# A change to a kernel

A Trainium2 kernel in raw Bass. Each change is traced through the code before it is run; then its result is given, and at the end why.

## The inputs

The reference program's inputs, by name, type and shape:

~~~text
x: float32 [2, 512, 64, 64]
L0_conv_q_w1: float32 [256, 512]
L0_conv_q_g1: float32 [256]
L0_conv_q_b1: float32 [256]
L0_conv_q_w2: float32 [256, 256]
L0_conv_q_g2: float32 [256]
L0_conv_q_b2: float32 [256]
L0_conv_k_w1: float32 [256, 1024]
L0_conv_k_g1: float32 [256]
L0_conv_k_b1: float32 [256]
L0_conv_k_w2: float32 [256, 256]
L0_conv_k_g2: float32 [256]
L0_conv_k_b2: float32 [256]
L0_conv_v_w: float32 [256, 1024]
L0_conv_v_g: float32 [256]
L0_conv_v_b: float32 [256]
L0_conv_o_w: float32 [512, 256]
L0_conv_o_g: float32 [512]
L0_conv_o_b: float32 [512]
~~~

## The kernel

This version passes the check below. Parts that the changes do not touch are left out, as marked.

~~~python
from contextlib import ExitStack
import concourse.bass as bass
from concourse import mybir
F32 = mybir.dt.float32
F32R = mybir.dt.float32r
ALU = mybir.AluOpType
ACT = mybir.ActivationFunctionType
AX = mybir.AxisListType
P = 128
BATCH, C, HW, TC = 2, 512, 4096, 256
GROUP = 16
NC = C // P
NO = TC // P
BLK = 512
NBLK = HW // BLK
TPB = BLK // P
NT = HW // P
NJ = HW // BLK
HELD = 5
CHUNK = 1024
NCH = HW // CHUNK
PAIR = 2 * BLK
NPAIR = HW // PAIR
HALF = BLK // 2
W_COLS = TC // NPAIR
Q_STEPS = NBLK + 1
SCALE = float(TC) ** -0.5
EPS = 1e-5
# ... lines 29 to 31 left out
NWQ, NWKV = 6, 10
NW = NWQ + NWKV
RING_V, RING_S, RING_T, RING_PT, RING_CTX = 4, 2, 2, 3, 2
START = 8
def build(nc, x, w_proj, w_glob, w_out, affine, v_affine, ident_in, group_in, out):
    with ExitStack() as ctx:
        def sem(name):
            return ctx.enter_context(nc.semaphore(name))
        def sb(name, shape, dt=F32, stack=ctx):
            return stack.enter_context(nc.sbuf_tensor(name, shape, dt))
        aff = sb("aff", [P, 24])
        vaff = sb("vaff", [P, 2, TC])
        ident = sb("ident", [P, P])
        group_mean = sb("group_mean", [P, P])
        bn_part = sb("bn_part", [P, NC, NBLK, 6])
        max_part = sb("max_part", [P, NC, NBLK])
        mean_var = sb("mean_var", [P, NC, 2])
        mean_g = sb("mean_g", [P, NC])
        small = sb("small", [P, 6, NC])
        x_max = sb("x_max", [P, NC])
        rstd = sb("rstd", [P, NC])
        x_bias = sb("x_bias", [P, NC])
        e_bias = sb("e_bias", [P, NC])
        e_part = sb("e_part", [P, NC, NPAIR])
        ex_part = sb("ex_part", [P, NC, NPAIR])
        e_sum = sb("e_sum", [P, NC])
        ex_sum = sb("ex_sum", [P, NC])
        g_vec = sb("g_vec", [P, NC])
        k_bias = sb("k_bias", [P, NO])
        v_bias = sb("v_bias", [P, TC])
        blk_max = sb("blk_max", [P, NJ])
        neg_max = sb("neg_max", [P, 2])
        row_sums = sb("row_sums", [P, 2, NCH])
        row_sum = sb("row_sum", [P, 1])
        row_inv = sb("row_inv", [P, 2])
        q_raw = sb("q_raw", [P, 2, NO, P])
        q_hi = sb("q_hi", [P, 2, NO, P], F32R)
        q_lo = sb("q_lo", [P, 2, NO, P], F32R)
        x_res = sb("x_res", [P, 2, BLK])
        with ExitStack() as region:
            x_img = sb("x_img", [P, NC, HW], stack=region)
            w_raw = sb("w_raw", [P, NW, TC], stack=region)
            wq_hi = sb("wq_hi", [P, NWQ, TC], F32R, region)
            wq_lo = sb("wq_lo", [P, NWQ, TC], F32R, region)
            e_img = sb("e_img", [P, 2, PAIR], stack=region)
            wg_raw = sb("wg_raw", [P, 2 * NC, TC], stack=region)
            g_wide = sb("g_wide", [P, NC, P], stack=region)
            x_hi_odd = sb("x_hi_odd", [P, NC, BLK], F32R, region)
            x_lo_odd = sb("x_lo_odd", [P, NC, BLK], F32R, region)
        WEIGHTS_END = (NW + 2 * NWQ) * TC // (2 * TC)
        k_hi = sb("k_hi", [P, NO, HW], F32R)
        k_lo = sb("k_lo", [P, NO, HW], F32R)
        v_hl = sb("v_hl", [P, NT, 2 * TC], F32R)
        with ExitStack() as region:
            x_blk = sb("x_blk", [P, NC, BLK], F32, region)
            x_hi = sb("x_hi", [P, NC, BLK], F32R, region)
            x_lo = sb("x_lo", [P, NC, BLK], F32R, region)
            w_hi = sb("w_hi", [P, NWKV, TC], F32R, region)
            w_lo = sb("w_lo", [P, NWKV, TC], F32R, region)
            h_hi = sb("h_hi", [P, NO, BLK], F32R, region)
            h_lo = sb("h_lo", [P, NO, BLK], F32R, region)
            lin = sb("lin", [P, 2 * NO, BLK], F32, region)
            v_tmp = sb("v_tmp", [P, 2, TC], F32, region)
        scores = sb("scores", [P, HW])
        probs = sb("probs", [P, 2, CHUNK])
        pt_hi = sb("pt_hi", [P, RING_PT, BLK], F32R)
# ... lines 98 to 101 left out
        wo_lo = sb("wo_lo", [P, NO, C], F32R)
        ctx_part = sb("ctx_part", [P, TC])
        ctx_row = sb("ctx_row", [P, TC])
        y_out = sb("y_out", [P, NC, BLK])
        q_dram = nc.dram_tensor("q_scratch", (BATCH, NO, P, HW), F32, kind="Internal").ap()
        ps = ctx.enter_context(nc.psum_tensor("ps", [P, 8, BLK], F32))
        S_BANK, T_BANK, CTX_BANK, CT_BANK, O_BANK, V_BANK = 0, 2, 4, 6, 7, 4
        const_in = sem("const_in")
        img_in = [sem(f"img_in{s}") for s in range(NBLK)]
        img_ready = sem("img_ready")
        wq_in, wkv_in, wg_in, wo_in = sem("wq_in"), sem("wkv_in"), sem("wg_in"), sem("wo_in")
        wq_hi_done, wq_split, wkv_hi_done, wkv_split = (
            sem("wq_hi_done"), sem("wq_split"), sem("wkv_hi_done"), sem("wkv_split"))
        wo_hi_done, wo_split = sem("wo_hi_done"), sem("wo_split")
        first_stats, first_max, x_max_done = sem("first_stats"), sem("first_max"), sem("x_max_done")
        glob_step, rstd_ready, wv_scaled = sem("glob_step"), sem("rstd_ready"), sem("wv_scaled")
        stat_step = sem("stat_step")
        piece_in, piece_read = sem("piece_in"), sem("piece_read")
        mean_ready, var_ready = sem("mean_ready"), sem("var_ready")
        stat_mean, stat_var, ve_ready, sqrt_done = (
            sem("stat_mean"), sem("stat_var"), sem("ve_ready"), sem("sqrt_done"))
        coef_ready, e_bias_ready, e_done, ex_done, g_ready, glob_ready, glob_done = (
            sem("coef_ready"), sem("e_bias_ready"), sem("e_done"), sem("ex_done"), sem("g_ready"),
            sem("glob_ready"), sem("glob_done"))
        x_in = [sem("x_in0"), sem("x_in1")]
        x_arrived = sem("x_arrived")
        xq_norm, xkv_norm, xh_ready, xl_ready = sem("xq_norm"), sem("xkv_norm"), sem("xh_ready"), sem("xl_ready")
        q1_ready, q2_ready, k1_ready, k2_ready = sem("q1_ready"), sem("q2_ready"), sem("k1_ready"), sem("k2_ready")
        q1_out, q2_out, k1_out, k2_out = sem("q1_out"), sem("q2_out"), sem("k1_out"), sem("k2_out")
        h_hi_done, h_split, k_hi_done, k_split = sem("h_hi_done"), sem("h_split"), sem("k_hi_done"), sem("k_split")
        v_ready, v_read, v_hi_done, v_split = (
# ... lines 133 to 146 left out
        def key_cols(j):
            return slice(j * BLK, (j + 1) * BLK)
        HALVES = (slice(0, HALF), slice(HALF, BLK))
        def q_half(b, n, h):
            return b * (4 * NBLK) + n * 2 + h
        def kv_half(b, blk, h):
            return b * (4 * NBLK) + 2 * NBLK + blk * 2 + h
        def results(b, n, oc):
            return b * (NBLK * NO) + n * NO + oc
        @block.gpsimd
        def _(pool):
            for s in (xl_ready, q1_ready, q2_ready, q1_out, q2_out, h_split, k_split, v_read, v_split,
                      q_stored, scores_ready, scores_copied, max_ready, probs_ready, tposed, pt_split,
                      pv_done, inv_ready, part_ready, ctx_ready, ct_ready, ct_split, o_ready, o_relu, y_ready,
                      piece_read, e_done, ex_done, k1_out, k2_out,
                      *y_stored):
                pool.sem_inc(s, START)
            def add_residual(g, co):
                pool.wait_ge(o_relu, START + g * NC + co + 1)
                pool.wait_ge(x_res_in[co % 2], g * (16 * NC // 2) + 16 * (co // 2) + 16)
                nc.gpsimd.tensor_tensor(y_out[:, co], y_out[:, co], x_res[:, co % 2], ALU.add)\
                    .then_inc(y_ready, 1)
            def normalise(b, blk, h):
                pool.wait_ge(x_in[h], b * (16 * (NBLK - 1)) + blk * 16)
                pool.sem_inc(x_arrived, 1)
                cols = slice(h * HALF, (h + 1) * HALF)
                for c in range(NC):
                    last = nc.gpsimd.tensor_scalar(x_blk[:, c, cols], x_blk[:, c, cols], rstd[:, c:c + 1],
                                                   x_bias[:, c:c + 1], ALU.mult, ALU.add)
                last.then_inc(xkv_norm, 1)
            def h_low(b, n):
                for oc in range(NO):
                    pool.wait_ge(h_hi_done, 2 * results(b, 0, 0) + n * NO + oc + 1)
                    nc.gpsimd.tensor_tensor(h_lo[:, oc], lin[:, oc], h_hi[:, oc].bitcast(F32), ALU.subtract)\
                        .then_inc(h_split, 1)
            def q_weights_low(b):
                pool.wait_ge(wq_hi_done, b + 1)
                nc.gpsimd.tensor_tensor(wq_lo[:], w_raw[:, 0:NWQ], wq_hi[:].bitcast(F32), ALU.subtract)\
                    .then_inc(wq_split, 1)
            def scale_values_weights(b, pair):
                pool.wait_ge(wkv_in, b * 16 + 16)
                cols = bass.ds(pair * W_COLS, W_COLS)
                weights = w_raw[:, NWQ + WV:NWQ + WV + NC, cols]
                nc.gpsimd.tensor_tensor(weights, weights, vaff[:, 0:1, cols].broadcast_to([P, NC, W_COLS]), ALU.mult)\
                    .then_inc(wv_scaled, 1)
            def kv_weights_low(b, pair):
                cols = bass.ds(pair * W_COLS, W_COLS)
                pool.wait_ge(wkv_hi_done, b * NPAIR + pair + 1)
                nc.gpsimd.tensor_tensor(w_lo[:, :, cols], w_raw[:, NWQ:, cols], w_hi[:, :, cols].bitcast(F32),
                                        ALU.subtract).then_inc(wkv_split, 1)
            def image(b, more_images):
                h_low(b, 0)
# ... lines 199 to 210 left out
                pool.wait_ge(wo_hi_done, b + 1)
                nc.gpsimd.tensor_tensor(wo_lo[:], x_res[:], wo_hi[:].bitcast(F32), ALU.subtract).then_inc(wo_split, 1)
                with pool.Fori(0, NBLK - 1) as blk:
                    for co in range(NC):
# ... lines 215 to 225 left out
        def _(sp):
            def load_block(b, n):
                sp.dma_start(x_img[:, :, key_cols(n)], x[bass.ds(b, 1), :, :, key_cols(n)]
                             .rearrange("b c p n -> p (b c) n")).then_inc(img_in[n], 16)
            def load_weights(rows, done):
                sp.dma_start(w_raw[:, rows], w_proj.rearrange("(r p) o -> p r o", p=P)[:, rows]).then_inc(done, 16)
            def load_q_weights(b):
                sp.wait_ge(pv_done, START + b * (NT * NJ) - (NJ - -(-WEIGHTS_END // TPB)))
                load_weights(slice(0, NWQ), wq_in)
                load_block(b, 2)
                load_block(b, 3)
            def load_rest(b):
                sp.wait_ge(pv_done, START + b * (NT * NJ))
                load_weights(slice(NWQ, NW), wkv_in)
                for n in range(4, NBLK):
                    load_block(b, n)
                sp.dma_start(wg_raw[:], w_glob.rearrange("(r p) o -> p r o", p=P)).then_inc(wg_in, 16)
            def arrived(b, blocks):
                for n in blocks:
                    sp.wait_ge(img_in[n], b * 16 + 16)
                    sp.sem_inc(img_ready, 1)
            def load_half(b, blk, h):
                sp.dma_start(x_blk[:, :, h * HALF:(h + 1) * HALF],
                             x[bass.ds(b, 1), :, :, bass.ds(blk * BLK + h * HALF, HALF)]
                             .rearrange("b c p n -> p (b c) n")).then_inc(x_in[h], 16)
            def store_q(b, n):
                for oc in range(NO):
                    sp.wait_ge(q2_out, START + results(b, n, oc) + 1)
                    sp.dma_start(q_dram[bass.ds(b, 1), oc, :, bass.ds(n * BLK, BLK)]
                                 .rearrange("b p n -> p (b n)"), lin[:, NO + oc, :]).then_inc(q_stored, 16)
            def load_q(b, tile, slot):
                sp.dma_start(q_raw[:, slot], q_dram[bass.ds(b, 1), :, :, bass.ds(tile * P, P)]
                             .rearrange("b o p n -> p (b o) n")).then_inc(q_in[slot], 16)
            def load_res(b, blk, co):
                sp.dma_start(x_res[:, co % 2], x[bass.ds(b, 1), co, :, bass.ds(blk * BLK, BLK)]
                             .rearrange("b p n -> p (b n)")).then_inc(x_res_in[co % 2], 16)
            def load_piece(b, blk, c):
                sp.dma_start(x_res[:, 0], x[1:][bass.ds(b, 1), c, :, bass.ds(blk * BLK, BLK)]
                             .rearrange("b p n -> p (b n)")).then_inc(piece_in, 16)
# ... lines 265 to 315 left out
            sp.dma_start(aff[:], affine).then_inc(const_in, 16)
            sp.dma_start(vaff[:], v_affine).then_inc(const_in, 16)
            sp.dma_start(ident[:], ident_in).then_inc(const_in, 16)
            sp.dma_start(group_mean[:], group_in).then_inc(const_in, 16)
# ... lines 320 to 330 left out
        def _(act):
            def q_weights_high(b):
                act.wait_ge(wq_in, b * 16 + 16)
                nc.scalar.copy(wq_hi[:], w_raw[:, 0:NWQ]).then_inc(wq_hi_done, 1)
            def deviation(b):
                act.wait_ge(ve_ready, b + 1)
                nc.scalar.activation(small[:, 1], small[:, 0], ACT.Sqrt).then_inc(sqrt_done, 1)
            def x_high_block(b, n, hi, parts=(slice(0, BLK),)):
                act.wait_ge(xq_norm, b * Q_STEPS + n + 1)
                act.wait_ge(q1_ready, START + results(b, n, 0) - 2 * NO)
                for part in parts:
                    nc.scalar.copy(hi[:, :, part], x_blk[:, :, part]).then_inc(xh_ready, 2 // len(parts))
            def x_high_half(b, blk, h):
                act.wait_ge(xkv_norm, b * (2 * (NBLK - 1)) + 2 * (blk - 1) + h + 1)
                act.wait_ge(v_ready, (b * NBLK + blk) * TPB - TPB + 2 * (h + 1))
                cols = slice(h * HALF, (h + 1) * HALF)
                nc.scalar.copy(x_hi[:, :, cols], x_blk[:, :, cols]).then_inc(xh_ready, 1)
            def relu(bank, ready, out_sem, count, gain, bias):
                act.wait_ge(ready, count)
                nc.scalar.activation(lin[:, bank], ps[:, bank], ACT.Relu, bias=bias, scale=gain).then_inc(out_sem, 1)
            def finish_q1(b, n):
                act.wait_ge(h_split, START + 2 * results(b, 0, 0) + n * NO)
                for oc in range(NO):
                    relu(oc, q1_ready, q1_out, START + results(b, n, oc) + 1, aff[:, QG1 + oc:QG1 + oc + 1],
                         aff[:, QB1 + oc:QB1 + oc + 1])
            def finish_q2(b, n):
                act.wait_ge(q_stored, START + 16 * results(b, n, 0))
                for oc in range(NO):
                    relu(NO + oc, q2_ready, q2_out, START + results(b, n, oc) + 1, aff[:, QG2 + oc:QG2 + oc + 1],
                         aff[:, QB2 + oc:QB2 + oc + 1])
            def finish_k1(b, n):
                for oc in range(NO):
                    relu(oc, k1_ready, k1_out, results(b, n, oc) + 1, aff[:, KG1 + oc:KG1 + oc + 1],
                         k_bias[:, oc:oc + 1])
            def finish_k2(b, n):
                act.wait_ge(q_stored, START + b * (16 * NO * NBLK) + 16 * NO * NBLK)
                act.wait_ge(k_split, START + results(b, n, 0))
                for oc in range(NO):
                    relu(NO + oc, k2_ready, k2_out, results(b, n, oc) + 1, aff[:, KG2 + oc:KG2 + oc + 1],
                         aff[:, KB2 + oc:KB2 + oc + 1])
            def global_exp(b, pair, chunks):
                for c in chunks:
                    act.wait_ge(ex_done, START + (b * NPAIR + pair) * NC + c - 1)
                    nc.scalar.activation(e_img[:, c % 2], x_img[:, c, bass.ds(pair * PAIR, PAIR)], ACT.Exp,
                                         bias=e_bias[:, c:c + 1], scale=rstd[:, c:c + 1],
                                         accum_out=e_part[:, c, bass.ds(pair, 1)]).then_inc(e_done, 1)
            def kv_weights_high(b, pair):
                act.wait_ge(wv_scaled, b * NPAIR + pair + 1)
                cols = bass.ds(pair * W_COLS, W_COLS)
                nc.scalar.copy(w_hi[:, :, cols], w_raw[:, NWQ:, cols]).then_inc(wkv_hi_done, 1)
            def kv_block(b, blk, last):
                finish_k1(b, blk)
                if last:
                    q_high(0, b * (NT // 2), b * (NJ * NT))
                    q_high(1, b * (NT // 2), b * (NJ * NT))
                else:
                    for h in range(2):
                        x_high_half(b, blk + 1, h)
                finish_k2(b, blk)
            def q_high(slot, pair, scored):
                act.wait_ge(q_in[slot], pair * 16 + 16)
                act.wait_ge(scores_ready, START + scored)
                nc.scalar.copy(q_hi[:, slot], q_raw[:, slot]).then_inc(q_hi_done, 1)
            def exponential(t, parity, c):
                if c == 0:
                    act.wait_ge(max_ready, START + t + 1)
                    act.wait_ge(inv_ready, START + t - 1)
                act.wait_ge(tposed, START + t * (2 * NCH) + 2 * c - 2)
                nc.scalar.activation(probs[:, c % 2], scores[:, c * CHUNK:(c + 1) * CHUNK], ACT.Exp,
                                     bias=neg_max[:, parity:parity + 1],
                                     accum_out=row_sums[:, parity, c:c + 1]).then_inc(probs_ready, 1)
            def pt_high(t, j):
                act.wait_ge(tposed, START + t * NJ + j + 1)
                act.wait_ge(pv_done, START + t * NJ + j + 1 - (2 if j < 2 else RING_PT))
                nc.scalar.copy(pt_hi[:, j % RING_PT], ps[:, T_BANK + j % RING_T]).then_inc(pt_hi_done, 1)
            def ctx_part_out(t, parity):
                act.wait_ge(pv_done, START + t * NJ + NJ)
                act.wait_ge(inv_ready, START + t + 1)
                act.wait_ge(ctx_ready, START + t)
                nc.scalar.activation(ctx_part[:], ps[:, CTX_BANK + parity, TC:2 * TC], ACT.Copy,
                                     scale=row_inv[:, parity:parity + 1]).then_inc(part_ready, 1)
            def ct_high(t, y0, i):
                act.wait_ge(ct_ready, START + t + 1)
                if i == 0:
                    act.wait_ge(o_ready, START + y0)
                nc.scalar.copy(ct_hi[:, :, i * P:(i + 1) * P], ps[:, CT_BANK, 0:TC].rearrange("p (o n) -> p o n", o=NO))\
                    .then_inc(ct_hi_done, 1)
            def project_out(g, co):
                act.wait_ge(o_ready, START + g * NC + co + 1)
                act.wait_ge(y_stored[co], START + g * 16)
                nc.scalar.activation(y_out[:, co], ps[:, O_BANK - co % 2], ACT.Relu,
                                     bias=aff[:, OB + co:OB + co + 1], scale=aff[:, OG + co:OG + co + 1])\
                    .then_inc(o_relu, 1)
            def attend(b, blk, last, more_images):
                g = b * NBLK + blk
                for i in range(TPB):
# ... lines 427 to 429 left out
                        pt_high(t, j)
                        if j in (1, 3):
                            exponential(t, i % 2, 2 + j // 2)
                        if i > 0 and j == 2:
                            ctx_part_out(t - 1, (i - 1) % 2)
                        if i > 0 and j == 4:
                            ct_high(t - 1, g * NC, i - 1)
                        if j == 5 and (not last or i < TPB - 2):
                            q_high(i % 2, g * (TPB // 2) + i // 2 + 1, t * NJ + NJ)
                    if i == TPB - 1:
                        if last and more_images:
                            q_weights_high(b + 1)
                            deviation(b + 1)
                        ctx_part_out(t, i % 2)
                        ct_high(t, g * NC, i)
                    if i == TPB - 1:
                        project_out(g, 0)
                        if last and more_images:
                            x_high_block(b + 1, 0, x_hi, HALVES)
                        project_out(g, 1)
                    if more:
                        exponential(t + 1, (i + 1) % 2, 0)
                        exponential(t + 1, (i + 1) % 2, 1)
                project_out(g, 2)
                project_out(g, 3)
                if last and more_images:
                    x_high_block(b + 1, 1, x_hi_odd)
            def image(b, more_images):
                act.wait_ge(y_stored[0], START + b * (16 * NBLK))
                finish_q1(b, 0)
                act.wait_ge(e_bias_ready, b + 1)
# ... lines 461 to 504 left out
        def _(pe):
            def three(out_ap, terms, done):
                n = len(terms)
                for k, (w, m) in enumerate(terms):
                    last = nc.tensor.matmul(out_ap, w, m, start=(k == 0), stop=(k == n - 1))
                last.then_inc(done, 1)
            def linear(bank, w_hi, w_lo, row, chunks, oc, hi, lo, done):
                cols = slice(oc * P, (oc + 1) * P)
                terms = []
                for c in range(chunks):
                    terms += [(w_hi[:, row + c, cols], hi[:, c]), (w_lo[:, row + c, cols], hi[:, c]),
                              (w_hi[:, row + c, cols], lo[:, c])]
                three(ps[:, bank], terms, done)
            def q1(b, n, hi, lo):
                pe.wait_ge(xl_ready, START + q_half(b, n, 1) + 1)
                for oc in range(NO):
                    pe.wait_ge(q1_out, START + results(b, n, oc) + 1 - NO)
                    linear(oc, wq_hi, wq_lo, WQ1, NC, oc, hi, lo, q1_ready)
            def q2(b, n):
                pe.wait_ge(h_split, START + 2 * results(b, 0, 0) + n * NO + NO)
                for oc in range(NO):
                    pe.wait_ge(q2_out, START + results(b, n, oc) + 1 - NO)
                    linear(NO + oc, wq_hi, wq_lo, WQ2, NO, oc, h_hi, h_lo, q2_ready)
# ... lines 528 to 540 left out
            def values(g, u):
                pe.wait_ge(v_read, START + g * TPB + u + 1 - RING_V)
                cols = slice(u * P, (u + 1) * P)
                terms = []
                for c in range(NC):
                    terms += [(x_hi[:, c, cols], w_hi[:, WV + c]), (x_hi[:, c, cols], w_lo[:, WV + c]),
                              (x_lo[:, c, cols], w_hi[:, WV + c])]
                three(ps[:, V_BANK + u % RING_V, 0:TC], terms, v_ready)
            def score(t, slot, j):
                pe.wait_ge(scores_copied, START + t * NJ + j + 1 - RING_S)
                terms = []
                for c in range(NO):
                    terms += [(q_hi[:, slot, c], k_hi[:, c, key_cols(j)]), (q_hi[:, slot, c], k_lo[:, c, key_cols(j)]),
                              (q_lo[:, slot, c], k_hi[:, c, key_cols(j)])]
                three(ps[:, S_BANK + j % RING_S], terms, scores_ready)
            def turn(t, j):
                if j % 2 == 0:
                    pe.wait_ge(probs_ready, START + t * NCH + j // 2 + 1)
                pe.wait_ge(pt_split, START + t * NJ + j + 1 - RING_T)
                for k in range(BLK // P):
                    at = (j % 2) * BLK + k * P
                    last = nc.tensor.transpose(ps[:, T_BANK + j % RING_T, k * P:(k + 1) * P],
                                               probs[:, (j // 2) % 2, at:at + P], ident[:])
                last.then_inc(tposed, 1)
            def context(t, parity, j):
                if j == 0:
                    pe.wait_ge(ctx_ready, START + t + 1 - RING_CTX)
                pe.wait_ge(pt_split, START + t * NJ + j + 1)
                bank = ps[:, CTX_BANK + parity]
                for k in range(BLK // P):
                    m = j * (BLK // P) + k
                    cols = slice(k * P, (k + 1) * P)
                    nc.tensor.matmul(bank, pt_hi[:, j % RING_PT, cols], v_hl[:, m], start=(m == 0), stop=False)
                    last = nc.tensor.matmul(bank[:, 0:TC], pt_lo[:, j % RING_PT, cols], v_hl[:, m, 0:TC],
                                            start=False, stop=(m == NT - 1))
                last.then_inc(pv_done, 1)
            def turn_context(t, y0, i):
                pe.wait_ge(ctx_ready, START + t + 1)
                pe.wait_ge(ct_split, START + t)
                if i == 0:
                    pe.wait_ge(o_relu, START + y0)
                for c in range(NO):
                    last = nc.tensor.transpose(ps[:, CT_BANK, c * P:(c + 1) * P], ctx_row[:, c * P:(c + 1) * P], ident[:])
                last.then_inc(ct_ready, 1)
            def project_out(g, co):
                if co == 0:
                    pe.wait_ge(ct_split, START + g * TPB + TPB)
                pe.wait_ge(o_relu, START + g * NC + (co - 1 if co >= 2 else 0))
                cols = slice(co * P, (co + 1) * P)
                terms = []
                for c in range(NO):
                    terms += [(wo_hi[:, c, cols], ct_hi[:, c]), (wo_lo[:, c, cols], ct_hi[:, c]),
                              (wo_hi[:, c, cols], ct_lo[:, c])]
                three(ps[:, O_BANK - co % 2], terms, o_ready)
# ... lines 595 to 631 left out
            def group_means(b):
                pe.wait_ge(stat_mean, b + 1)
                pe.wait_ge(scores_copied, START + b * (NT * NJ))
                nc.tensor.matmul(ps[:, S_BANK, 0:NC], group_mean[:], small[:, 2], start=True, stop=True)\
                    .then_inc(mean_ready, 1)
            def group_variances(b):
                pe.wait_ge(stat_var, b + 1)
                nc.tensor.matmul(ps[:, S_BANK, 0:NC], group_mean[:], small[:, 3], start=True, stop=True)\
                    .then_inc(var_ready, 1)
            def image(b, more_images):
# ... lines 642 to 654 left out
                for oc in range(NO):
                    for c in range(NC):
                        nc.tensor.matmul(ps[:, 7, 8 + oc:9 + oc], wg_raw[:, c, oc * P:(oc + 1) * P], g_vec[:, c:c + 1],
                                         start=(c == 0), stop=(c == NC - 1))
                for c in range(NC):
                    last = nc.tensor.matmul(ps[:, 6, 0:TC], g_wide[:, c], wg_raw[:, NC + c], start=(c == 0),
                                            stop=(c == NC - 1))
                last.then_inc(glob_ready, 1)
# ... lines 663 to 669 left out
                    score(b * NT, 0, j)
                with pe.Fori(0, NBLK - 1) as blk:
                    attend(b, blk, False, more_images)
                attend(b, NBLK - 1, True, more_images)
            pe.wait_ge(const_in, 64)
            group_means(0)
            group_variances(0)
            with pe.Fori(0, BATCH - 1) as b:
                image(b, True)
            image(BATCH - 1, False)
        @block.vector
        def _(dve):
            def x_normalise(b, n, source):
                dve.wait_ge(xl_ready, START + q_half(b, n, 0))
                for c in range(NC):
                    last = nc.vector.tensor_scalar(x_blk[:, c], source(c), rstd[:, c:c + 1], x_bias[:, c:c + 1],
                                                   ALU.mult, ALU.add)
                last.then_inc(xq_norm, 1)
            def x_low_block(b, n, hi, lo, parts=(slice(0, BLK),)):
                for k, part in enumerate(parts):
                    dve.wait_ge(xh_ready, q_half(b, n, 0) + 2 * (k + 1) // len(parts))
                    nc.vector.tensor_tensor(lo[:, :, part], x_blk[:, :, part], hi[:, :, part].bitcast(F32),
                                            ALU.subtract).then_inc(xl_ready, 2 // len(parts))
            def x_low_half(b, blk, h):
                dve.wait_ge(xh_ready, kv_half(b, blk, h) + 1)
                cols = slice(h * HALF, (h + 1) * HALF)
                nc.vector.tensor_tensor(x_lo[:, :, cols], x_blk[:, :, cols], x_hi[:, :, cols].bitcast(F32),
                                        ALU.subtract).then_inc(xl_ready, 1)
            def q1_high(b, n):
                dve.wait_ge(q2_ready, START + results(b, n, 0))
                for oc in range(NO):
                    dve.wait_ge(q1_out, START + results(b, n, oc) + 1)
                    nc.vector.tensor_copy(h_hi[:, oc], lin[:, oc]).then_inc(h_hi_done, 1)
            def q1_low(b, n):
                for oc in range(NO):
                    dve.wait_ge(h_hi_done, 2 * results(b, 0, 0) + n * NO + oc + 1)
                    nc.vector.tensor_tensor(h_lo[:, oc], lin[:, oc], h_hi[:, oc].bitcast(F32), ALU.subtract)\
                        .then_inc(h_split, 1)
            def k1_high(b, blk):
                for oc in range(NO):
                    dve.wait_ge(k1_out, START + results(b, blk, oc) + 1)
                    nc.vector.tensor_copy(h_hi[:, oc], lin[:, oc]).then_inc(h_hi_done, 1)
            def split_k(b, blk, oc):
                cols = bass.ds(blk * BLK, BLK)
                dve.wait_ge(k2_out, START + results(b, blk, oc) + 1)
                nc.vector.tensor_copy(k_hi[:, oc, cols], lin[:, NO + oc]).then_inc(k_hi_done, 1)
                dve.wait_ge(k_hi_done, results(b, blk, oc) + 1)
                nc.vector.tensor_tensor(k_lo[:, oc, cols], lin[:, NO + oc], k_hi[:, oc, cols].bitcast(F32),
                                        ALU.subtract).then_inc(k_split, 1)
            def v_parts(blk, u):
                m = blk * TPB + u
                return v_hl[:, bass.ds(m, 2), 0:TC], v_hl[:, bass.ds(m, 2), TC:2 * TC]
            def v_add(g, u):
                n = g * TPB + u
                dve.wait_ge(v_ready, n + 2)
                dve.wait_ge(v_split, START + n)
                nc.vector.tensor_tensor(v_tmp[:], ps[:, V_BANK + u:V_BANK + u + 2, 0:TC],
                                        v_bias[:].rearrange("p (a c) -> p a c", a=1).broadcast_to([P, 2, TC]), ALU.add)\
                    .then_inc(v_read, 2)
            def v_high(g, blk, u):
                dve.wait_ge(v_read, START + g * TPB + u + 2)
                nc.vector.tensor_scalar(v_parts(blk, u)[0], v_tmp[:], 0.0, None, ALU.max).then_inc(v_hi_done, 2)
            def v_low(g, blk, u):
                dve.wait_ge(v_hi_done, g * TPB + u + 2)
                hi, lo = v_parts(blk, u)
                nc.vector.scalar_tensor_tensor(out=lo, in0=v_tmp[:], scalar=0.0, in1=hi.bitcast(F32), op0=ALU.max,
                                               op1=ALU.subtract).then_inc(v_split, 2)
            def kv_block(b, blk, last):
                g = b * NBLK + blk
# ... lines 739 to 754 left out
            def global_sum(b, pair, chunks):
                for c in chunks:
                    dve.wait_ge(e_done, START + (b * NPAIR + pair) * NC + c + 1)
                    nc.vector.scalar_tensor_tensor(out=e_img[:, c % 2], in0=e_img[:, c % 2], scalar=1.0,
                                                   in1=x_img[:, c, bass.ds(pair * PAIR, PAIR)], op0=ALU.mult,
                                                   op1=ALU.mult, accum_out=ex_part[:, c, bass.ds(pair, 1)])\
                        .then_inc(ex_done, 1)
            def piece_stats(b, blk, c):
                dve.wait_ge(piece_in, (b * NBLK + blk) * (16 * TPB) + 16 * c + 16)
                nc.vector.tensor_reduce(max_part[:, c, bass.ds(blk, 1)], x_res[:, 0], AX.X, ALU.max)
                nc.vector.bn_stats(bn_part[:, c, bass.ds(blk, 1)].rearrange("p a s -> p (a s)"), x_res[:, 0])\
                    .then_inc(piece_read, 1)
            def copy_scores(t, j):
                if j % 2 == 0:
                    dve.wait_ge(probs_ready, START + (t - 1) * NCH + j // 2 + 1)
                if j == 0:
                    dve.wait_ge(max_ready, START + t)
                dve.wait_ge(scores_ready, START + t * NJ + j + 1)
                nc.vector.tensor_scalar(scores[:, key_cols(j)], ps[:, S_BANK + j % RING_S], SCALE, None, ALU.mult,
                                        ALU.max, accum_out=blk_max[:, j:j + 1]).then_inc(scores_copied, 1)
            def row_max(t, parity):
                dve.wait_ge(scores_copied, START + t * NJ + NJ)
                nc.vector.tensor_reduce(neg_max[:, parity:parity + 1], blk_max[:], AX.X, ALU.max, negate=True)\
                    .then_inc(max_ready, 1)
            def pt_low(t, j):
                dve.wait_ge(pt_hi_done, t * NJ + j + 1)
                nc.vector.tensor_tensor(pt_lo[:, j % RING_PT], ps[:, T_BANK + j % RING_T],
                                        pt_hi[:, j % RING_PT].bitcast(F32), ALU.subtract).then_inc(pt_split, 1)
            def row_inverse(t, parity):
                dve.wait_ge(probs_ready, START + t * NCH + NCH)
                dve.wait_ge(inv_ready, START + t)
                nc.vector.tensor_reduce(row_sum[:], row_sums[:, parity], AX.X, ALU.add).then_inc(sum_done, 1)
                dve.wait_ge(sum_done, t + 1)
                dve.wait_ge(part_ready, START + t - 1)
                nc.vector.reciprocal(row_inv[:, parity:parity + 1], row_sum[:]).then_inc(inv_ready, 1)
            def finish_context(t, parity):
                dve.wait_ge(part_ready, START + t + 1)
                dve.wait_ge(ct_ready, START + t)
                nc.vector.scalar_tensor_tensor(out=ctx_row[:], in0=ps[:, CTX_BANK + parity, 0:TC],
                                               scalar=row_inv[:, parity:parity + 1], in1=ctx_part[:],
                                               op0=ALU.mult, op1=ALU.add).then_inc(ctx_ready, 1)
            def ct_low(t, i):
                dve.wait_ge(ct_hi_done, t + 1)
                nc.vector.tensor_tensor(ct_lo[:, :, i * P:(i + 1) * P],
                                        ps[:, CT_BANK, 0:TC].rearrange("p (o n) -> p o n", o=NO),
                                        ct_hi[:, :, i * P:(i + 1) * P].bitcast(F32), ALU.subtract).then_inc(ct_split, 1)
            def q_low(t, slot):
                dve.wait_ge(q_hi_done, t + 1)
                nc.vector.tensor_tensor(q_lo[:, slot], q_raw[:, slot], q_hi[:, slot].bitcast(F32), ALU.subtract)\
                    .then_inc(q_split, 1)
            def attend(b, blk, last, more_images):
                g = b * NBLK + blk
                for i in range(TPB):
# ... lines 808 to 832 left out
                            q_low(t + 2, i % 2)
                    if own:
                        finish_context(t, i % 2)
                        if more:
                            copy_scores(t + 1, HELD)
                        ct_low(t, i)
                        if last and more_images:
                            coefficients(b + 1)
                            exp_bias(b + 1)
                            first_blocks(b + 1, lambda: None)
                        if more:
                            for j in range(HELD + 1, NJ):
                                copy_scores(t + 1, j)
                            row_max(t + 1, (i + 1) % 2)
            STAT_STEPS, GLOB_STEPS = 8, 6
            def link(b, done, steps, n, ins):
                ins.then_inc(done, 1)
                dve.wait_ge(done, b * steps + n)
            def channel_means(b, first):
                if not first:
                    dve.wait_ge(piece_read, START + b * NT)
                    nc.vector.tensor_reduce(x_max[:], max_part[:], AX.X, ALU.max).then_inc(x_max_done, 1)
                for c in range(NC):
                    last = nc.vector.bn_aggr(mean_var[:, c], bn_part[:, c])
                link(b, stat_step, STAT_STEPS, 1, last)
                nc.vector.tensor_copy(small[:, 2], mean_var[:, :, 0]).then_inc(stat_mean, 1)
            def channel_variances(b):
                dve.wait_ge(mean_ready, b + 1)
                link(b, stat_step, STAT_STEPS, 2, nc.vector.tensor_copy(mean_g[:], ps[:, S_BANK, 0:NC]))
                link(b, stat_step, STAT_STEPS, 3, nc.vector.tensor_tensor(small[:, 4], mean_var[:, :, 0], mean_g[:], ALU.subtract))
                link(b, stat_step, STAT_STEPS, 4, nc.vector.tensor_tensor(small[:, 4], small[:, 4], small[:, 4], ALU.mult))
                nc.vector.tensor_tensor(small[:, 3], small[:, 4], mean_var[:, :, 1], ALU.add).then_inc(stat_var, 1)
            def group_variance(b):
                dve.wait_ge(var_ready, b + 1)
                nc.vector.tensor_scalar(small[:, 0], ps[:, S_BANK, 0:NC], EPS, None, ALU.add).then_inc(ve_ready, 1)
            def coefficients(b):
                dve.wait_ge(sqrt_done, b + 1)
                link(b, stat_step, STAT_STEPS, 5, nc.vector.reciprocal(small[:, 4], small[:, 1]))
                link(b, stat_step, STAT_STEPS, 6, nc.vector.tensor_tensor(small[:, 5], small[:, 4], small[:, 4], ALU.mult))
                link(b, stat_step, STAT_STEPS, 7, nc.vector.tensor_tensor(small[:, 5], small[:, 5], small[:, 0], ALU.mult))
                link(b, stat_step, STAT_STEPS, 8, nc.vector.tensor_scalar(small[:, 5], small[:, 5], -0.5, 1.5, ALU.mult, ALU.add))
                nc.vector.tensor_tensor(rstd[:], small[:, 4], small[:, 5], ALU.mult).then_inc(rstd_ready, 1)
                dve.wait_ge(rstd_ready, b + 1)
                nc.vector.scalar_tensor_tensor(out=x_bias[:], in0=mean_g[:], scalar=-1.0, in1=rstd[:], op0=ALU.mult,
                                               op1=ALU.mult).then_inc(coef_ready, 1)
            def image_block(n):
                return lambda c: x_img[:, c, bass.ds(n * BLK, BLK)]
            def first_blocks(b, between):
                dve.wait_ge(coef_ready, b + 1)
                dve.wait_ge(img_ready, b * NBLK + 1)
                x_normalise(b, 0, image_block(0))
                between()
                x_low_block(b, 0, x_hi, x_lo, HALVES)
                dve.wait_ge(img_ready, b * NBLK + 2)
                x_normalise(b, 1, image_block(1))
                between()
                x_low_block(b, 1, x_hi_odd, x_lo_odd)
            def exp_bias(b):
                dve.wait_ge(x_max_done, b + 1)
                nc.vector.scalar_tensor_tensor(out=e_bias[:], in0=x_max[:], scalar=-1.0, in1=rstd[:], op0=ALU.mult,
                                               op1=ALU.mult).then_inc(e_bias_ready, 1)
            def image(b, more_images):
                q1_high(b, 0)
                with dve.Fori(1, NPAIR) as pair:
                    n = pair * 2
                    dve.wait_ge(img_ready, b * NBLK + pair * 2 + 2)
                    x_normalise(b, n, image_block(n))
                    global_sum(b, pair - 1, (0, 1))
                    x_low_block(b, n, x_hi, x_lo)
                    q1_high(b, n - 1)
                    x_normalise(b, n + 1, image_block(n + 1))
                    global_sum(b, pair - 1, (2, 3))
                    x_low_block(b, n + 1, x_hi_odd, x_lo_odd)
                    q1_high(b, n)
                x_normalise(b, NBLK, image_block(0))
                global_sum(b, NPAIR - 1, (0, 1))
                x_low_block(b, NBLK, x_hi, x_lo)
                q1_high(b, NBLK - 1)
                q1_low(b, NBLK - 1)
                global_sum(b, NPAIR - 1, (2, 3))
                dve.wait_ge(ex_done, START + (b + 1) * (NPAIR * NC))
                nc.vector.tensor_reduce(e_sum[:], e_part[:], AX.X, ALU.add)
                link(b, glob_step, GLOB_STEPS, 1, nc.vector.tensor_reduce(ex_sum[:], ex_part[:], AX.X, ALU.add))
                link(b, glob_step, GLOB_STEPS, 2, nc.vector.reciprocal(small[:, 4], e_sum[:]))
                link(b, glob_step, GLOB_STEPS, 3, nc.vector.tensor_tensor(small[:, 4], small[:, 4], ex_sum[:], ALU.mult))
                link(b, glob_step, GLOB_STEPS, 4, nc.vector.tensor_tensor(small[:, 4], small[:, 4], mean_g[:], ALU.subtract))
                link(b, glob_step, GLOB_STEPS, 5, nc.vector.scalar_tensor_tensor(out=g_vec[:], in0=small[:, 4], scalar=1.0 / HW, in1=rstd[:],
                                                       op0=ALU.mult, op1=ALU.mult))
                for c in range(NC):
                    last = nc.vector.tensor_scalar(g_wide[:, c], group_mean[:], 0.0, g_vec[:, c:c + 1], ALU.mult,
                                                   ALU.add)
                last.then_inc(g_ready, 1)
                dve.wait_ge(glob_ready, b + 1)
                nc.vector.tensor_tensor(k_bias[:], ps[:, 7, 8:8 + NO], aff[:, KG1:KG1 + NO], ALU.mult)
                link(b, glob_step, GLOB_STEPS, 6, nc.vector.tensor_tensor(v_bias[:], ps[:, 6, 0:TC], vaff[:, 0], ALU.mult))
                nc.vector.tensor_tensor(k_bias[:], k_bias[:], aff[:, KB1:KB1 + NO], ALU.add)
                nc.vector.tensor_tensor(v_bias[:], v_bias[:], vaff[:, 1], ALU.add).then_inc(glob_done, 1)
                dve.wait_ge(glob_done, b + 1)
                with dve.Fori(0, NBLK - 1) as blk:
                    kv_block(b, blk, False)
                kv_block(b, NBLK - 1, True)
                for j in range(NJ):
                    copy_scores(b * NT, j)
                row_max(b * NT, 0)
                with dve.Fori(0, NBLK - 1) as blk:
                    attend(b, blk, False, more_images)
                attend(b, NBLK - 1, True, more_images)
            maxima = iter(range(NBLK))
            def next_max():
                n = next(maxima)
                nc.vector.tensor_reduce(max_part[:, :, n], x_img[:, :, key_cols(n)], AX.X, ALU.max)\
                    .then_inc(first_max, 1)
            for n in range(NBLK):
# ... lines 946 to 962 left out
            dve.wait_ge(first_max, NBLK)
            nc.vector.tensor_reduce(x_max[:], max_part[:], AX.X, ALU.max).then_inc(x_max_done, 1)
            exp_bias(0)
            with dve.Fori(0, BATCH - 1) as b:
                image(b, True)
            image(BATCH - 1, False)
def kernel(**inputs):
# ... lines 970 to 973 left out
    def per_channel(v):
        return v.reshape(-1, P).T
# ... lines 976 to 978 left out
    affine = np.concatenate([per_channel(a[n]) for n in
                             ("q_g1", "q_b1", "q_g2", "q_b2", "k_g1", "k_b1", "k_g2", "k_b2", "o_g", "o_b")], 1)
    v_affine = np.stack([np.repeat(a["v_g"][None], P, 0), np.repeat(a["v_b"][None], P, 0)], 1)
    channel = np.arange(P)
    same_group = channel[:, None] // GROUP == channel[None] // GROUP
    arrays = {
        "x": a["x"].reshape(BATCH, NC, P, HW),
        "w_proj": w_proj,
        "w_glob": w_glob,
# ... lines 988 to 995 left out
    args = [nc.dram_tensor(k, v.shape, F32, kind="ExternalInput").ap() for k, v in arrays.items()]
    out = nc.dram_tensor("out_0_dram", (BATCH, NC, P, HW), F32, kind="ExternalOutput").ap()
# ... lines 998 to 1001 left out
~~~

## The check

Each version is built for the chip and then run in the instruction-level simulator with its race detector on. The run must end, and the outputs must be finite and agree with the reference within bounds. A version can fail by a data race, a semaphore race, a deadlock, NaN or inf, wrong values, a read of memory that it has not written, or a refusal by the build. The simulator fills memory that was never written with NaN and refuses most reads of bytes that still belong to an earlier tile.

## Change 1, to the kernel above

~~~diff
--- before.py
+++ after.py
@@ -50,7 +50,7 @@
         small = sb("small", [P, 6, NC])
         x_max = sb("x_max", [P, NC])
         rstd = sb("rstd", [P, NC])
-        x_bias = sb("x_bias", [P, NC])
+        neg_mean = sb("neg_mean", [P, NC])
         e_bias = sb("e_bias", [P, NC])
         e_part = sb("e_part", [P, NC, NPAIR])
         ex_part = sb("ex_part", [P, NC, NPAIR])
@@ -114,7 +114,7 @@
             sem("wq_hi_done"), sem("wq_split"), sem("wkv_hi_done"), sem("wkv_split"))
         wo_hi_done, wo_split = sem("wo_hi_done"), sem("wo_split")
         first_stats, first_max, x_max_done = sem("first_stats"), sem("first_max"), sem("x_max_done")
-        glob_step, rstd_ready, wv_scaled = sem("glob_step"), sem("rstd_ready"), sem("wv_scaled")
+        glob_step, wv_scaled = sem("glob_step"), sem("wv_scaled")
         stat_step = sem("stat_step")
         piece_in, piece_read = sem("piece_in"), sem("piece_read")
         mean_ready, var_ready = sem("mean_ready"), sem("var_ready")
@@ -171,8 +171,8 @@
                 pool.sem_inc(x_arrived, 1)
                 cols = slice(h * HALF, (h + 1) * HALF)
                 for c in range(NC):
-                    last = nc.gpsimd.tensor_scalar(x_blk[:, c, cols], x_blk[:, c, cols], rstd[:, c:c + 1],
-                                                   x_bias[:, c:c + 1], ALU.mult, ALU.add)
+                    last = nc.gpsimd.tensor_scalar(x_blk[:, c, cols], x_blk[:, c, cols], neg_mean[:, c:c + 1],
+                                                   rstd[:, c:c + 1], ALU.add, ALU.mult)
                 last.then_inc(xkv_norm, 1)
             def h_low(b, n):
                 for oc in range(NO):
@@ -442,7 +442,6 @@
                             deviation(b + 1)
                         ctx_part_out(t, i % 2)
                         ct_high(t, g * NC, i)
-                    if i == TPB - 1:
                         project_out(g, 0)
                         if last and more_images:
                             x_high_block(b + 1, 0, x_hi, HALVES)
@@ -682,8 +681,8 @@
             def x_normalise(b, n, source):
                 dve.wait_ge(xl_ready, START + q_half(b, n, 0))
                 for c in range(NC):
-                    last = nc.vector.tensor_scalar(x_blk[:, c], source(c), rstd[:, c:c + 1], x_bias[:, c:c + 1],
-                                                   ALU.mult, ALU.add)
+                    last = nc.vector.tensor_scalar(x_blk[:, c], source(c), neg_mean[:, c:c + 1], rstd[:, c:c + 1],
+                                                   ALU.add, ALU.mult)
                 last.then_inc(xq_norm, 1)
             def x_low_block(b, n, hi, lo, parts=(slice(0, BLK),)):
                 for k, part in enumerate(parts):
@@ -845,36 +844,37 @@
                                 copy_scores(t + 1, j)
                             row_max(t + 1, (i + 1) % 2)
             STAT_STEPS, GLOB_STEPS = 8, 6
-            def link(b, done, steps, n, ins):
-                ins.then_inc(done, 1)
-                dve.wait_ge(done, b * steps + n)
+            def stat(b, n, ins):
+                ins.then_inc(stat_step, 1)
+                dve.wait_ge(stat_step, b * STAT_STEPS + n)
+            def glob(b, n, ins):
+                ins.then_inc(glob_step, 1)
+                dve.wait_ge(glob_step, b * GLOB_STEPS + n)
             def channel_means(b, first):
                 if not first:
                     dve.wait_ge(piece_read, START + b * NT)
                     nc.vector.tensor_reduce(x_max[:], max_part[:], AX.X, ALU.max).then_inc(x_max_done, 1)
                 for c in range(NC):
                     last = nc.vector.bn_aggr(mean_var[:, c], bn_part[:, c])
-                link(b, stat_step, STAT_STEPS, 1, last)
+                stat(b, 1, last)
                 nc.vector.tensor_copy(small[:, 2], mean_var[:, :, 0]).then_inc(stat_mean, 1)
             def channel_variances(b):
                 dve.wait_ge(mean_ready, b + 1)
-                link(b, stat_step, STAT_STEPS, 2, nc.vector.tensor_copy(mean_g[:], ps[:, S_BANK, 0:NC]))
-                link(b, stat_step, STAT_STEPS, 3, nc.vector.tensor_tensor(small[:, 4], mean_var[:, :, 0], mean_g[:], ALU.subtract))
-                link(b, stat_step, STAT_STEPS, 4, nc.vector.tensor_tensor(small[:, 4], small[:, 4], small[:, 4], ALU.mult))
+                stat(b, 2, nc.vector.tensor_copy(mean_g[:], ps[:, S_BANK, 0:NC]))
+                stat(b, 3, nc.vector.tensor_tensor(small[:, 4], mean_var[:, :, 0], mean_g[:], ALU.subtract))
+                stat(b, 4, nc.vector.tensor_tensor(small[:, 4], small[:, 4], small[:, 4], ALU.mult))
                 nc.vector.tensor_tensor(small[:, 3], small[:, 4], mean_var[:, :, 1], ALU.add).then_inc(stat_var, 1)
             def group_variance(b):
                 dve.wait_ge(var_ready, b + 1)
                 nc.vector.tensor_scalar(small[:, 0], ps[:, S_BANK, 0:NC], EPS, None, ALU.add).then_inc(ve_ready, 1)
             def coefficients(b):
                 dve.wait_ge(sqrt_done, b + 1)
-                link(b, stat_step, STAT_STEPS, 5, nc.vector.reciprocal(small[:, 4], small[:, 1]))
-                link(b, stat_step, STAT_STEPS, 6, nc.vector.tensor_tensor(small[:, 5], small[:, 4], small[:, 4], ALU.mult))
-                link(b, stat_step, STAT_STEPS, 7, nc.vector.tensor_tensor(small[:, 5], small[:, 5], small[:, 0], ALU.mult))
-                link(b, stat_step, STAT_STEPS, 8, nc.vector.tensor_scalar(small[:, 5], small[:, 5], -0.5, 1.5, ALU.mult, ALU.add))
-                nc.vector.tensor_tensor(rstd[:], small[:, 4], small[:, 5], ALU.mult).then_inc(rstd_ready, 1)
-                dve.wait_ge(rstd_ready, b + 1)
-                nc.vector.scalar_tensor_tensor(out=x_bias[:], in0=mean_g[:], scalar=-1.0, in1=rstd[:], op0=ALU.mult,
-                                               op1=ALU.mult).then_inc(coef_ready, 1)
+                stat(b, 5, nc.vector.reciprocal(small[:, 4], small[:, 1]))
+                stat(b, 6, nc.vector.tensor_tensor(small[:, 5], small[:, 4], small[:, 4], ALU.mult))
+                stat(b, 7, nc.vector.tensor_tensor(small[:, 5], small[:, 5], small[:, 0], ALU.mult))
+                stat(b, 8, nc.vector.tensor_scalar(small[:, 5], small[:, 5], -0.5, 1.5, ALU.mult, ALU.add))
+                nc.vector.tensor_tensor(rstd[:], small[:, 4], small[:, 5], ALU.mult)
+                nc.vector.tensor_scalar(neg_mean[:], mean_g[:], -1.0, None, ALU.mult).then_inc(coef_ready, 1)
             def image_block(n):
                 return lambda c: x_img[:, c, bass.ds(n * BLK, BLK)]
             def first_blocks(b, between):
@@ -912,19 +912,19 @@
                 global_sum(b, NPAIR - 1, (2, 3))
                 dve.wait_ge(ex_done, START + (b + 1) * (NPAIR * NC))
                 nc.vector.tensor_reduce(e_sum[:], e_part[:], AX.X, ALU.add)
-                link(b, glob_step, GLOB_STEPS, 1, nc.vector.tensor_reduce(ex_sum[:], ex_part[:], AX.X, ALU.add))
-                link(b, glob_step, GLOB_STEPS, 2, nc.vector.reciprocal(small[:, 4], e_sum[:]))
-                link(b, glob_step, GLOB_STEPS, 3, nc.vector.tensor_tensor(small[:, 4], small[:, 4], ex_sum[:], ALU.mult))
-                link(b, glob_step, GLOB_STEPS, 4, nc.vector.tensor_tensor(small[:, 4], small[:, 4], mean_g[:], ALU.subtract))
-                link(b, glob_step, GLOB_STEPS, 5, nc.vector.scalar_tensor_tensor(out=g_vec[:], in0=small[:, 4], scalar=1.0 / HW, in1=rstd[:],
-                                                       op0=ALU.mult, op1=ALU.mult))
+                glob(b, 1, nc.vector.tensor_reduce(ex_sum[:], ex_part[:], AX.X, ALU.add))
+                glob(b, 2, nc.vector.reciprocal(small[:, 4], e_sum[:]))
+                glob(b, 3, nc.vector.tensor_tensor(small[:, 4], small[:, 4], ex_sum[:], ALU.mult))
+                glob(b, 4, nc.vector.tensor_tensor(small[:, 4], small[:, 4], mean_g[:], ALU.subtract))
+                glob(b, 5, nc.vector.scalar_tensor_tensor(out=g_vec[:], in0=small[:, 4], scalar=1.0 / HW,
+                                                          in1=rstd[:], op0=ALU.mult, op1=ALU.mult))
                 for c in range(NC):
                     last = nc.vector.tensor_scalar(g_wide[:, c], group_mean[:], 0.0, g_vec[:, c:c + 1], ALU.mult,
                                                    ALU.add)
                 last.then_inc(g_ready, 1)
                 dve.wait_ge(glob_ready, b + 1)
                 nc.vector.tensor_tensor(k_bias[:], ps[:, 7, 8:8 + NO], aff[:, KG1:KG1 + NO], ALU.mult)
-                link(b, glob_step, GLOB_STEPS, 6, nc.vector.tensor_tensor(v_bias[:], ps[:, 6, 0:TC], vaff[:, 0], ALU.mult))
+                glob(b, 6, nc.vector.tensor_tensor(v_bias[:], ps[:, 6, 0:TC], vaff[:, 0], ALU.mult))
                 nc.vector.tensor_tensor(k_bias[:], k_bias[:], aff[:, KB1:KB1 + NO], ALU.add)
                 nc.vector.tensor_tensor(v_bias[:], v_bias[:], vaff[:, 1], ALU.add).then_inc(glob_done, 1)
                 dve.wait_ge(glob_done, b + 1)
~~~

### Trace

1. The hunks in order:
   - `x_bias` [P, NC] becomes `neg_mean` [P, NC], same shape.
   - Semaphore `rstd_ready` is removed.
   - Pool `normalise` uses `neg_mean` then `rstd`, with ops add, mult.
   - ACT `attend` merges two adjacent `if i == TPB - 1:` blocks.
   - DVE `x_normalise` gets the same operand swap.
   - `link` becomes `stat` (on `stat_step`, 8 per image) and `glob` (on `glob_step`, 6 per image).
   - `coefficients` drops the increment and wait after the `rstd` write, and writes `neg_mean` in place of `x_bias`.
   - The global section is renamed to `glob`.

2. Space and names. `neg_mean` has the 16 bytes per partition of `x_bias`, so the total does not move. No printed line still names `x_bias`, `rstd_ready` or `link`. Lines 946 to 962 are left out and may call the statistics functions, but those keep their names and arguments.

3. Arithmetic. Before: x*rstd + (-mean*rstd). After: (x + (-mean))*rstd. These are equal up to rounding. `neg_mean` is written by `tensor_scalar(neg_mean[:], mean_g[:], -1.0, None, ALU.mult)` before its readers' `coef_ready`. The operands are [P, 1] fp32 scalars of one dtype, and the Trainium skill's page on DVE scalar operands asks that two pointer scalars share a dtype, which holds on the vector engine. On Pool the same form with two [P, 1] scalars was already used; only the order of the two and the ops changed. Values and legality hold.

4. ACT merge. Both conditions are the same compile-time test on `i`, and the blocks were consecutive. The sequence is still `ctx_part_out`, `ct_high`, `project_out(g, 0)`, the optional `x_high_block`, `project_out(g, 1)`. Nothing is reordered on that queue.

5. Counts of `stat_step`. Image 0: steps 1 to 8 wait for 1 to 8, with one increment each. Image 1: `1 * 8 + n`, so 9 to 16. The removed `rstd_ready` step was a separate semaphore, so 8 remains the right count. `glob_step`: 1 to 6, then 7 to 12. Both agree with the constants, and no wait is left without its increment.

6. Inside `coefficients`. `stat(b, 8, ...)` waits for `small[:, 5]` before the `rstd` multiply reads it, and `small[:, 4]` was covered by step 5. The `neg_mean` write reads `mean_g`, which step 2 waited for in `channel_variances`. It does not read `rstd`, so the removed wait is not needed between these two instructions. That closes the pair itself. The remaining question is which later reader of `rstd` relied on `dve.wait_ge(rstd_ready, b + 1)`.

7. Readers of `rstd`, one by one.
   - `x_normalise`: `first_blocks` begins with `dve.wait_ge(coef_ready, b + 1)`. `coef_ready` is attached to the `neg_mean` write, which follows the `rstd` write on the strict FIFO vector queue. The kernel relies throughout on the last of several vector instructions to signal the earlier ones, as in `last.then_inc(xq_norm, 1)` after four writes. This reader is covered.
   - Pool `normalise`: it comes after `x_in` loads, later in the image. Some of that ordering is in left-out lines, but a wait on any vector instruction after `first_blocks` is beyond `coef_ready`. Nothing here changed.
   - ACT `global_exp`: `act.wait_ge(e_bias_ready, b + 1)` follows a vector instruction after `rstd`, so it is covered.
   - `exp_bias`: this needs its own step.

8. `exp_bias(b)` reads `in1=rstd[:]` after a single wait, `dve.wait_ge(x_max_done, b + 1)`. Is that wait enough for `rstd`?
   - Image 0: the tail issues `dve.wait_ge(first_max, NBLK)`, the `x_max` reduction, then `exp_bias(0)`. The setup before it is partly left out, but if `first_blocks(0, ...)` ran there, its `coef_ready` wait closes the read.
   - Image 1: in `attend`, under `if last and more_images:`, the printed order is `coefficients(b + 1)`, `exp_bias(b + 1)`, `first_blocks(b + 1, lambda: None)`. With b = 0 the vector queue holds: wait `stat_step` >= 16; `rstd` write with no increment; `neg_mean` write, `coef_ready` to 2; wait `x_max_done` >= 2; `e_bias` instruction reading `rstd`; only then wait `coef_ready` >= 2.

9. Could `x_max_done` = 2 imply the `rstd` write? Its second increment comes from `channel_means(1, False)`, whose reduction is issued before the means, the variances and the square root. `coefficients(1)` first waits `sqrt_done` >= 2, which depends through `ve_ready`, `stat_var` and `stat_mean` on instructions after that reduction. So `x_max_done` is already 2 when `coefficients(1)` begins, and the wait passes at once. It says nothing about `rstd`.

10. Does queue order close it? The Trainium skill's VectorE page states that the DRAIN does not make a same-engine read-after-write safe without a semaphore, and measured stale reads between consecutive ops. It also measured that one intervening op removes the stale data, and the `neg_mean` write is one such op. That is a measured timing effect on the chip, not a semaphore order. The same page says the vendor's compiler treats a same-engine read-after-write as needing a semaphore. The kernel does so in every printed chain: `sum_done` before the reciprocal, `k_hi_done` before `split_k`'s subtraction, and `coef_ready` before `x_normalise`. Before the change `rstd_ready` supplied that order for `exp_bias`; now no wait stands between the write and the read.

11. Remaining places. `e_bias` readers wait on `e_bias_ready`, unchanged. The image 1 write of `rstd` over image 0's value is ordered with old readers exactly as the `rstd` and `x_bias` writes were. In the global section, `e_sum` is covered by the `glob` step 1 wait on the following reduction, and `k_bias` by step 6. `mean_g` in `glob` step 4 and `rstd` in the `g_vec` step come long after `coef_ready`. These all hold.

12. Weighing. Counts, values and space hold, and no wait is starved, so neither a deadlock nor wrong arithmetic is expected. One fault remains: in image 1, the write of `rstd` in `coefficients` and its read in `exp_bias` are on the vector engine with no wait between that covers the write. It is on the printed path on every run. With the race detector on, the forecast is a reported data race on `rstd`; the intervening op leaves a small chance that it is not flagged.

Verdict before the run: it fails with a data race (chance of passing: 6 in 100).

### Result

The version failed with a data race.

~~~text
RaceCondition: Single-core race (core 0)
READ(rstd) without proper synchronization with prior op WRITE(rstd) which is DVE instruction #1046, but this READ is only synchronized with DVE instructions through #1045.
Prior Instruction I-7715 : DVE TensorTensor wait:S[stat_step]>=16 out=[dt.float32@rstd_set:[[4, 128], [1, 4]]] in=[dt.float32@small_set+16:[[24, 128], [1, 4]], dt.float32@small_set+20:[[24, 128], [1, 4]]] op=AluOpType.mult 
Current Instruction I-7718 : DVE TensorScalarPtr wait:S[x_max_done]>=2 out=[dt.float32@e_bias_set:[[4, 128], [1, 4]]] in=[dt.float32@x_max_set:[[4, 128], [1, 4]], -1, dt.float32@rstd_set:[[4, 128], [1, 4]]] op0=AluOpType.mult reverse0=False op1=AluOpType.mult reverse1=False apply_transpose=False is_tensor_scalar_addr=False is_scalar_tensor_tensor=True is_tensor_tensor_scan=False negate_second_output=False  update:S[e_bias_ready]++1
~~~

## Trying a fix

Steps 8 to 10 found this fault. Write #1046, I-7715, is the `rstd` multiply, and I-7718 is `exp_bias(1)`, whose `x_max_done` wait leaves it ordered only through #1045. A wait on `coef_ready` inside `exp_bias` supplies the missing order.

~~~diff
--- before.py
+++ after.py
@@ -889,4 +889,5 @@
                 x_low_block(b, 1, x_hi_odd, x_lo_odd)
             def exp_bias(b):
+                dve.wait_ge(coef_ready, b + 1)
                 dve.wait_ge(x_max_done, b + 1)
                 nc.vector.scalar_tensor_tensor(out=e_bias[:], in0=x_max[:], scalar=-1.0, in1=rstd[:], op0=ALU.mult,
~~~

`coef_ready` rises with the `neg_mean` write, which follows the `rstd` write on the vector queue, so the read is ordered after both. Its count is one per image, and `coefficients(b)` precedes `exp_bias(b)`, for image 0 likely in left-out lines, so `b + 1` is reached. No memory or increment is added. A later fault hidden by this one is the remaining risk, and a small one, since the other readers already wait. Chance of passing: 94 in 100.

The patched version passed the check.

The run confirms that ordering `exp_bias` behind the `neg_mean` write closes the race; the patched version was not run on a chip. The patch cures the fault and keeps the whole change; it also orders the `e_bias` instruction after the `neg_mean` write, whose value that instruction does not read. The text before the run ties "only through #1045" to the `x_max_done` wait, but that bound comes from the wait `stat_step` >= 16. For Pool's `normalise`, "the other readers already wait" rests on left-out lines.

## Why change 1 failed

The deciding rule fits the message and the Trainium skill's VectorE page: on the vector engine, a read of what the same engine wrote needs a wait or an explicit drain that covers the write. Before the change, `dve.wait_ge(rstd_ready, b + 1)`, placed for the `x_bias` instruction, also protected the later read in `exp_bias`.

Harm to a chip is unclear: the `neg_mean` write intervenes, and that one intervening instruction removes the stale read is a measurement, not a stated guarantee. Not run on a chip.

The trace in hindsight. Steps 8 and 9 decided it, and they hold: in image 1 the one wait in `exp_bias` was already met when `coefficients` began.

Step 8 rested image 0 on left-out lines, with "if `first_blocks(0, ...)` ran there". The race reported belongs to image 1. Step 7's Pool reader also rested on left-out lines; the pass with that reader untouched supports it. Step 12's doubt whether the intervening operation would hide the race from the detector is settled: it did not.

To carry over. When a change drops a wait, even one that the next instruction no longer needs, list every later read or overwrite that the wait ordered and find, for each, another wait that still orders it.
